# A change to a kernel

A Trainium2 kernel in raw Bass. Each change is traced through the code before it is run; then its result is given, and at the end why.

## The inputs

The reference program's inputs, by name, type and shape:

~~~text
x: float32 [3125, 768]
src: int32 [53125]
dst: int32 [53125]
L0_gnn_W1: float32 [768, 2048]
L0_gnn_att_src1: float32 [4, 512]
L0_gnn_att_dst1: float32 [4, 512]
L0_gnn_b1: float32 [2048]
L0_gnn_W2: float32 [2048, 768]
L0_gnn_att_src2: float32 [1, 768]
L0_gnn_att_dst2: float32 [1, 768]
L0_gnn_b2: float32 [768]
L0_mix_w_qkv: float32 [2304, 768]
L0_mix_w_proj: float32 [768, 768]
L0_mix_b_proj: float32 [768]
L0_mix_proj_mat: float32 [256, 64]
L0_ffn_Wr: float32 [768, 8]
L0_ffn_br: float32 [8]
L0_ffn_W1: float32 [8, 768, 192]
L0_ffn_b1: float32 [8, 192]
L0_ffn_W2: float32 [8, 192, 768]
L0_ffn_b2: float32 [8, 768]
L0_ffn_ln_g: float32 [768]
L0_ffn_ln_b: float32 [768]
~~~

## The kernel

This version passes the check below. Parts that the changes do not touch are left out, as marked.

~~~python
from contextlib import ExitStack, nullcontext
import concourse.bass as bass
from concourse import mybir
F32 = mybir.dt.float32
F32R = mybir.dt.float32r
I32 = mybir.dt.int32
ALU = mybir.AluOpType
ACT = mybir.ActivationFunctionType
AX = mybir.AxisListType
P = 128
N = 3125
NT = (N + P - 1) // P
# ... lines 13 to 15 left out
KC = D // P
# ... lines 17 to 41 left out
DHID = 192
# ... lines 43 to 72 left out
class Pool:
# ... lines 74 to 92 left out
    def sb(self, name, shape, dt=F32):
        return self.stack.enter_context(self.nc.sbuf_tensor(f"{self.tag}_{name}", shape, dt))
    def sb2(self, name, shape, dt=F32):
        return [self.sb(f"{name}{b}", shape, dt) for b in range(2)]
    def bank(self, name):
        return self.stack.enter_context(self.nc.psum_tensor(f"{self.tag}_{name}", [P, 512], F32))
    def sem(self, name):
        s = self.stack.enter_context(self.nc.semaphore(f"{self.tag}_{name}"))
        self.sems.append(s.num)
        Pool.live.add(s.num)
        return s
# ... lines 104 to 133 left out
def layernorm_stats(dve, x, st, mv, stats_done, stats_seen, mean_done, t):
# ... lines 135 to 138 left out
    dve.bn_aggr(mv[:, :], st[:, :, :]).then_inc(mean_done, 1)
def layernorm_rstd(pool, mv, vps, rstd, ln_eps, minus_half, mean_done, vps_done, rstd_done, t):
    pool.wait_ge(mean_done, t + 1)
    pool.tensor_tensor(vps[:, :], mv[:, 1:2], ln_eps[:, :], ALU.add).then_inc(vps_done, 1)
    pool.wait_ge(vps_done, t + 1)
    pool.tensor_tensor(rstd[:, :], vps[:, :], minus_half[:, :], ALU.pow).then_inc(rstd_done, 1)
class EdgeRanges:
# ... lines 146 to 149 left out
    def __init__(self, nc, io, dram, keep, t):
        self.io, self.dram, self.keep = io, dram, keep
# ... lines 152 to 166 left out
        (self.d_in, self.c_in, self.part_in, self.blocks_out, self.ints_out, self.ints_in, self.q_done, self.blk_done,
         self.counted, self.at_done, self.end_done, self.int_done, self.long_done) = (t.sem(n) for n in (
# ... lines 169 to 171 left out
    def fetch(self, sp):
        for buf, a in ((self.d, 0), (self.nxt, 1)):
            sp.dma_start(buf[:, :], self.io["edges"][1, a:a + EP].rearrange("(p c) -> p c", p=self.ROWS)).then_inc(self.d_in, 16)
# ... lines 175 to 212 left out
    def end(self, dve):
# ... lines 214 to 226 left out
        dve.tensor_tensor(self.halves[:, :], self.count[:, 1:5], self.count[:, 0:4], ALU.subtract).then_inc(self.end_done, 1)
        dve.tensor_copy(self.lo16[:, :], self.count[:, 1:4:2]).then_inc(self.int_done, 1)
        dve.wait_ge(self.end_done, 9)
        dve.tensor_tensor(self.span[:, 0:1], self.ends[:, 1:2], self.ends[:, 0:1], ALU.subtract).then_inc(self.int_done, 1)
# ... lines 231 to 255 left out
        dve.tensor_scalar(row[:, :, 1], self.ends_row[:, :, 1], self.all_of[:, 0:1], None, ALU.max).then_inc(self.long_done, 1)
# ... lines 257 to 263 stand in the diff
    with Pool(nc, "q") as s:
# ... lines 265 to 267 left out
        w1, att = s.sb2("w1", [P, HID]), s.sb("att", [P, 2, HID])
        junk, dots = s.sb("junk", [P, GC]), s.sb("dots", [P, KC, 2 * GH])
        x, xn = [s.sb(f"x{b}", [P, D]) for b in range(3)], [s.sb(f"xn{b}", [P, TROW1]) for b in range(XN)]
        xt_h = [s.sb(f"xt_h{b}", [P, KC, P], F32R) for b in range(XB)]
# ... lines 272 to 291 stand in the diff
        @blk.sync
        def _(sp):
            def load_x(t):
                if t >= 3:
                    sp.wait_ge(xn_done, t - 2)
# ... lines 297 to 301 left out
            def load_gnn(k):
                if k >= 2:
# ... lines 304 to 312 stand in the diff
            def store_alt(c):
                n = min(AT, NT - AT * c)
                sp.wait_ge(altc_done, c + 1)
# ... lines 316 to 324 stand in the diff
            for k in range(1, 3):
# ... lines 326 to 358 left out
            for c in range((NT - 2) // AT, (NT + AT - 1) // AT):
# ... lines 360 to 370 stand in the diff
                pool.memset(xn[b][:, D:D + 1], 1.0).then_inc(ones_set, 1)
            def rstd_of(t):
                layernorm_rstd(pool, mv, vps, rstd, keep["ln_eps"], keep["minus_half"], mean_done, vps_done, rstd_done, t)
            def squares(t):
                pool.wait_ge(qc_done, 2 * t + 2)
                if t:
                    pool.wait_ge(dsum_done, t)
                pool.tensor_tensor(sq[:, :], q[t % 2][:, :], q[t % 2][:, :], ALU.mult).then_inc(sq_done, 1)
# ... lines 379 to 387 left out
        def _(act):
            def weight_high(k):
                act.wait_ge(staged[k % 3], 16 * (k // 3 + 1))
                act.activation(w_hi[:, k, 0:D], stage[k % 3][:, :], ACT.Copy).then_inc(whi_done, 1)
# ... lines 392 to 404 stand in the diff
                    act.wait_ge(sq_done, t - 1)
                    act.wait_ge(qt_full, 2 * (t - 2) + 2)
                a, n = HALF[c]
                act.activation(q[t % 2][:, a:a + n], gemm[c][:, 0:n], ACT.Copy).then_inc(qc_done, 1)
            def al_copy(t, src):
                if t == 0:
                    act.wait_ge(ones_set, XN)
                if t >= XN:
                    act.wait_ge(row_out[t % XN], 16 * (t // XN))
                    act.wait_ge(alt_full, t - XN + 1)
                act.activation(xn[t % XN][:, D + 1:], src, ACT.Copy).then_inc(al_done, 1)
            def alt_copy(c):
# ... lines 417 to 429 stand in the diff
                weight_high(k)
            for t in range(NT + 1):
                if t < NT:
                    q_copy(t, 0)
                if t + 1 < NT and t + 1 != XB:
                    x_high(t + 1)
                if t < NT:
                    if t == LATE:
                        act.wait_ge(late_full, LATE)
                        for i in range(LATE):
                            al_copy(i, late[:, 2 * GH * i:2 * GH * i + 2 * GH])
                        x_high(XB)
# ... lines 442 to 449 stand in the diff
                alt_copy(c)
        @blk.vector
        def _(dve):
            def stats(t):
                dve.wait_ge(x_in[t % 3], 16 * (t // 3 + 1))
                if t:
                    dve.wait_ge(rstd_done, t)
                    dve.wait_ge(xn_done, t)
                layernorm_stats(dve, x[t % 3], st, mv, stats_done, stats_seen, mean_done, t)
            def normed(t):
                dve.wait_ge(rstd_done, t + 1)
                if t >= XN:
                    dve.wait_ge(row_out[t % XN], 16 * (t // XN))
                    dve.wait_ge(xt_full, 2 * (t - XN) + 2)
                dve.tensor_scalar(xn[t % XN][:, 0:D], x[t % 3][:, :], mv[:, 0:1], rstd[:, 0:1],
                                  ALU.subtract, ALU.mult).then_inc(xn_done, 1)
# ... lines 466 to 473 stand in the diff
                dve.wait_ge(whi_done, k + 1)
                dve.tensor_tensor(w_lo[:, k, 0:D], stage[k % 3][:, :], w_hi[:, k, 0:D].bitcast(F32),
                                  ALU.subtract).then_inc(wlo_done, 1)
# ... lines 477 to 489 left out
            def split_dots():
                dve.wait_ge(dot_done, KC * 2 * GH)
# ... lines 492 to 503 stand in the diff
                    dve.wait_ge(diag_done, t)
                dve.tensor_reduce(dsum[:, :], sq[:, :].rearrange("p (h d) -> p h d", d=DH), AX.X, ALU.add).then_inc(dsum_done, 1)
                dve.wait_ge(dsum_done, t + 1)
                dve.tensor_scalar(keep["diag"][:, t * HEADS:(t + 1) * HEADS].rearrange("p (g e i) -> p g e i", e=2, i=2),
                                  dsum[:, :].rearrange("p (g i e) -> p g e i", i=2, e=2),
                                  -0.5 * DH ** -0.5, None, ALU.mult).then_inc(diag_done, 1)
# ... lines 510 to 517 left out
            for t in range(NT + 1):
# ... lines 519 to 525 left out
                    dot(2 * t)
                    dot(2 * t + 1)
# ... lines 528 to 534 stand in the diff
                if 7 <= t < 15:
                    for j in (range(0, 3) if t % 2 else range(3, 5)):
# ... lines 537 to 544 left out
        def _(pe):
            def x_turns(t):
# ... lines 547 to 553 stand in the diff
                    mm.then_inc(xt_full, 1)
            def first_product(c):
                a, n = HALF[c]
                for k in range(KC):
                    if c == 0:
                        pe.wait_ge(wlo_done, k + 1)
                    pe.matmul(gemm[c][:, 0:n], xt_h[0][:, k, :], w_hi[:, k, a:a + n], start=(k == 0), stop=False)
                    pe.matmul(gemm[c][:, 0:n], xt_h[0][:, k, :], w_lo[:, k, a:a + n], start=False, stop=False)
                    mm = pe.matmul(gemm[c][:, 0:n], xt_l[0][:, k, :], w_hi[:, k, a:a + n], start=False, stop=(k == KC - 1))
                return mm
            def product(t, c):
                if c == 0:
                    pe.wait_ge(lo_done, 2 * t + 2)
                if t:
                    pe.wait_ge(qc_done, 2 * (t - 1) + c + 1)
                if c == 1 and t > LATE:
                    pe.wait_ge(al_done, t)
                if t == 0:
                    first_product(c).then_inc(gemm_full, 1)
                else:
# ... lines 574 to 576 left out
                    xb = t % XB
                    product3(pe, gemm[c][:, 0:n], [xt_h[xb][:, k, :] for k in range(KC)], [xt_l[xb][:, k, :] for k in range(KC)],
                             [w_hi[:, k, a:a + n] for k in range(KC)], [w_lo[:, k, a:a + n] for k in range(KC)]).then_inc(gemm_full, 1)
            def late_product(t):
                product3(pe, late[:, 2 * GH * t:2 * GH * t + 2 * GH], [xt_h[t][:, k, :] for k in range(KC)],
                         [xt_l[t][:, k, :] for k in range(KC)], [w_hi[:, k, A] for k in range(KC)],
                         [w_lo[:, k, A] for k in range(KC)]).then_inc(late_full, 1)
            def q_turns(t):
# ... lines 585 to 591 stand in the diff
                    mm.then_inc(qt_full, 1)
            def alt_turns(t):
                pe.wait_ge(al_done, t + 1)
# ... lines 595 to 597 left out
                pe.transpose(alt_turn[0:GH, i * P:(i + 1) * P], xn[t % XN][:, DST], keep["ident"][:, :]).then_inc(alt_full, 1)
# ... lines 599 to 617 left out
def mix_keys(nc, io, dram, keep, merged):
# ... lines 619 to 629 left out
    with Pool(nc, tag) as s:
        w_hi, w_lo = s.sb("w_hi", [P, KC, WK], F32R), s.sb("w_lo", [P, KC, WK], F32R)
        xt_h, xt_l = s.sb2("xt_h", [P, KC, P], F32R), s.sb2("xt_l", [P, KC, P], F32R)
        k_row, v, vsum = s.sb("k_row", [P, D]), s.sb2("v", [P, HEADS * VW]), s.sb("vsum", [P, D])
# ... lines 634 to 636 left out
        dsum, kd = s.sb("dsum", [P, HEADS]), s.sb2("kd", [P, HEADS])
        rmax, dgm, top = s.sb("rmax", [P, 1]), s.sb("dgm", [P, P]), s.sb("top", [P, 1])
# ... lines 639 to 644 stand in the diff
         alpha_done, vs_done, vsum_done, cx_full, acc_done, eps_full, eps_done) = (s.sem(n) for n in (
             "ones_set", "acc_set", "vsum_set", "run_set", "gemm_full", "kc_done", "vc_done", "kt_full", "kth_done", "ktl_done",
             "sq_done", "dsum_done", "kd_done", "dash_full", "mx_done", "nr_done", "exp_done", "rmax_done", "dgm_done",
             "top_full", "top_done", "run_done", "neg_done", "rd_done", "sc_done", "alpha_done", "vs_done", "vsum_done",
             "cx_full", "acc_done", "eps_full", "eps_done"))
        if merged:
            rows = s.sb("rows", [P, RING, TROW1])
            e, ef = s.sb2("e", [24, 2, P], I32), s.sb("ef", [24, 2, P])
            offs, mid = s.sb("offs", [P, 24]), s.sb("mid", [P, SG])
            rel, far = s.sb2("rel", [P, 24]), s.sb("far", [P, 24])
            pick = [s.sb(f"pick{b}", [P, 24], I32) for b in range(3)]
            pen, ald = s.sb("pen", [P, 4, 4, 2, SH]), s.sb2("ald", [P, 4 * P])
            wt, zmax = s.sb2("wt", [P, 2, P]), s.sb("zmax", [P, P])
# ... lines 658 to 660 left out
            e_in, ald_in, stored, rows_in = s.sem2("e_in"), s.sem2("ald_in"), s.sem("stored"), keep["rows_in"][0]
            (gather_go, ef_done, ids_full, rel_done, cen_done, sqr_done, far_done, pick_done, other_done, pen_done, z1_part,
             z2_done, z3_done, zmax_done, zt_full, mcol_done, dg_done, mrow_full, shift_done, wt_done, num_full, den_done,
             rden_done, out_done) = (s.sem(n) for n in (
# ... lines 665 to 672 left out
        staged, whi_done, wlo_done = [s.sem(f"staged{b}") for b in range(SR)], s.sem("whi_done"), s.sem("wlo_done")
# ... lines 674 to 691 left out
        def _(sp):
            with sp.If(mine(sp)):
# ... lines 694 to 698 left out
                        sp.dma_start(stage[n % SR], io["wqkvT"][k * P:(k + 1) * P, D + o:D + o + 384]).then_inc(staged[n % SR], 16)
# ... lines 700 to 707 stand in the diff
                        sp.wait_ge(ef_done, t - 1)
# ... lines 709 to 803 left out
        def _(act):
            with act.If(mine(act)):
                def result(u):
                    act.wait_ge(rden_done, u + 1)
                    if u:
# ... lines 809 to 814 stand in the diff
                        act.wait_ge(dsum_done, t)
                        act.wait_ge(kt_full, 2 * t)
                    act.activation(k_row[:, 384 * c:384 * c + 384], gemm[c][:, 0:384], ACT.Copy).then_inc(kc_done, 1)
                def v_copy(t, c):
                    act.wait_ge(gemm_full, 4 * t + 2 + c + 1)
# ... lines 820 to 822 left out
                    act.activation(vh, gemm[c][:, 0:384].rearrange("p (h d) -> p h d", d=DH), ACT.Copy).then_inc(vc_done, 1)
                def k_high(t, i):
# ... lines 825 to 827 left out
                    act.activation(kt_h[:, 3 * i:3 * i + 3, :].rearrange("p k n -> p (k n)"), gemm[i][:, 0:384],
                                   ACT.Copy).then_inc(kth_done, 1)
                def squares(t):
                    act.wait_ge(kc_done, 2 * t + 2)
                    act.activation(k_row[:, :], k_row[:, :], ACT.Square).then_inc(sq_done, 1)
# ... lines 833 to 852 left out
                def numbers(t):
# ... lines 854 to 856 left out
                    act.activation(ef[:, :, :].rearrange("g s p -> g (s p)"), e[t % 2][:, :, :].rearrange("g s p -> g (s p)"),
                                   ACT.Copy).then_inc(ef_done, 1)
# ... lines 859 to 862 left out
                def weights_high(c):
                    for n in range(KC * c, KC * c + KC):
# ... lines 865 to 870 stand in the diff
                        u = set_of(t, quarter)
# ... lines 872 to 883 left out
                        if quarter == 3 and 1 <= t <= NT:
# ... lines 885 to 890 stand in the diff
                            squares(t)
                if merged:
                    result(SETS - 1)
# ... lines 894 to 899 stand in the diff
                    if t:
# ... lines 901 to 959 left out
                def k_low(t, i):
                    dve.wait_ge(kth_done, 2 * t + i + 1)
                    dve.tensor_tensor(kt_l[:, 3 * i:3 * i + 3, :].rearrange("p k n -> p (k n)"), gemm[i][:, 0:384],
                                      kt_h[:, 3 * i:3 * i + 3, :].rearrange("p k n -> p (k n)").bitcast(F32),
                                      ALU.subtract).then_inc(ktl_done, 1)
                def diag(t):
                    dve.wait_ge(sq_done, t + 1)
                    if t:
                        dve.wait_ge(kd_done, t)
                    dve.tensor_reduce(dsum[:, :], k_row[:, :].rearrange("p (h d) -> p h d", d=DH), AX.X, ALU.add).then_inc(dsum_done, 1)
                    dve.wait_ge(dsum_done, t + 1)
# ... lines 971 to 973 left out
                def indices(t):
# ... lines 975 to 980 left out
                    src = cx[:, 0:24].rearrange("p (s g c) -> p s c g", s=4, g=2)
# ... lines 982 to 985 left out
                    dve.tensor_tensor(rel[b][:, :], rel[b][:, :], offs[:, :], ALU.subtract).then_inc(cen_done, 1)
# ... lines 987 to 1044 left out
                def shift(u):
                    dve.wait_ge(mrow_full, u + 1)
                    z = wt[u % 2]
                    dve.tensor_tensor(z[:, :, :], z[:, :, :], zbank[:, P:2 * P].unsqueeze(1).to_broadcast([P, 2, P]),
                                      ALU.subtract).then_inc(shift_done, 1)
                def denominator(u):
# ... lines 1051 to 1055 left out
                    if u:
                        dve.wait_ge(out_done, 2 * u)
# ... lines 1058 to 1063 stand in the diff
                                      ALU.subtract).then_inc(wlo_done, 1)
                if merged:
                    indices(0)
                    penalty(0)
                for t in range(NT + 2):
                    for quarter in range(4):
# ... lines 1070 to 1091 left out
                        if nx is not None:
# ... lines 1093 to 1098 stand in the diff
                            if t < NT:
# ... lines 1100 to 1113 left out
        def _(pe):
# ... lines 1115 to 1121 stand in the diff
                        pe.wait_ge(kc_done, 2 * t + c - 1)
                    o = slice(384 * c, 384 * c + 384)
                    operands = (pe, gemm[c % 2][:, 0:384], [xt_h[t % 2][:, k, :] for k in range(KC)],
                                [xt_l[t % 2][:, k, :] for k in range(KC)], [w_hi[:, k, o] for k in range(KC)],
                                [w_lo[:, k, o] for k in range(KC)])
                    if t == 0:
                        product3_parts(*operands, wlo_done, KC * c).then_inc(gemm_full, 1)
                    else:
                        product3(*operands).then_inc(gemm_full, 1)
# ... lines 1131 to 1223 left out
def setup(nc, io, keep, s):
# ... lines 1225 to 1232 left out
    with Pool(nc, "st") as t:
        loaded, made = t.sem("loaded"), t.sem("made")
# ... lines 1235 to 1244 left out
def setup_mix(nc, io, keep, s):
    keep["pj_h"], keep["pj_l"] = s.sb("pj_h", [P, M], F32R), s.sb("pj_l", [P, M], F32R)
    keep["diag"], keep["lo16"] = s.sb("diag", [P, NT * HEADS]), s.sb("lo16", [1, 2 * P], I32)
    with Pool(nc, "sm") as t:
        raw, scaled = t.sb("raw", [P, M]), t.sb("scaled", [P, M])
        loaded, scale_done, hi_done, lo_done = (t.sem(n) for n in ("loaded", "scale_done", "hi_done", "lo_done"))
# ... lines 1251 to 1256 left out
        def _(dve):
# ... lines 1258 to 1260 left out
            dve.tensor_copy(keep["pj_h"][:, :], scaled[:, :]).then_inc(hi_done, 1)
            dve.wait_ge(hi_done, 1)
            dve.tensor_tensor(keep["pj_l"][:, :], scaled[:, :], keep["pj_h"][:, :].bitcast(F32),
                              ALU.subtract).then_inc(lo_done, 1)
def phase_f(nc, io, dram, keep):
    with Pool(nc, "f") as s:
# ... lines 1267 to 1277 left out
        bias_done, turn_full, hi_done, lo_done, prod_full, r1_done, exp_done, elu_done = (s.sem(n) for n in (
# ... lines 1279 to 1339 left out
        def _(dve):
            def low(t, b, g):
# ... lines 1342 to 1406 left out
def phase_g(nc, io, dram, keep):
    NK = HID // P
    with Pool(nc, "g") as s:
# ... lines 1410 to 1418 left out
        ones_set, turn_full, hi_done, lo_done, prod_full, row_done, dot_done = (s.sem(n) for n in (
# ... lines 1420 to 1481 left out
        def _(dve):
            def low(t, b, g):
# ... lines 1484 to 1535 left out
def aggregate_general(nc, io, dram, keep, layer):
# ... lines 1537 to 1543 left out
    with Pool(nc, f"x{layer}") as s:
# ... lines 1545 to 1624 left out
        def _(dve):
            with dve.If(too_long(dve)):
# ... lines 1627 to 1645 left out
                def group(at, n, T):
# ... lines 1647 to 1670 left out
                    chain(dve.tensor_tensor(wt[:, :, :], z[:, :, :], mrow[:, 0:HD].unsqueeze(1).to_broadcast([P, SLOTS, HD]),
                                            ALU.subtract))
# ... lines 1673 to 1715 left out
def mix_out(nc, io, dram, keep, merged):
    GR = P // TW
    S = GR * SLOTS
# ... lines 1719 to 1723 left out
    with Pool(nc, "m" if merged else "c") as s:
# ... lines 1725 to 1727 left out
        qt_h, qt_l = s.sb2("qt_h", [P, KC, P], F32R), s.sb2("qt_l", [P, KC, P], F32R)
        qp, qpt = s.sb("qp", [P, HEADS * M]), s.sb2("qpt", [P, 4 * P])
        mx, nb, rdn = s.sb("mx", [P, 2]), s.sb2("nb", [P, HEADS]), s.sb("rdn", [P, HEADS])
        att, at = s.sb2("att", [P, D]), s.sb("at", [P, KC, P])
        x = [s.sb(f"x{i}", [P, D]) for i in range(XR)]
        bias, eps = s.sb("bias", [P, D]), s.sb("eps", [P, 1])
        dash, turn = [s.bank(f"dash{i}") for i in range(2)], s.bank("turn")
# ... lines 1735 to 1740 stand in the diff
             "eps_set", "bias_done", "xb_done", "dash_full", "mx_done", "nb_done", "exp_done", "turn_full", "qpa_done",
             "qpd_done", "num_full", "rdn_done", "att_done", "atr_full", "at_done", "proj_full", "res_done"))
        if merged:
# ... lines 1744 to 1746 left out
            ald, own = s.sb2("ald", [P, P]), s.sb2("own", [P, TROW2])
            rel = s.sb("rel", [P, SLOTS, GR])
            wt = s.sb2("wt", [P, SLOTS, GR, TW])
            zmax, dg = s.sb("zmax", [P, P]), s.sb("dg", [P, P])
            mcol, zs, zself, m2, dself, den, rden = (s.sb(n, [P, 1]) for n in ("mcol", "zs", "zself", "m2", "dself", "den", "rden"))
            wself = s.sb2("wself", [P, 1])
# ... lines 1753 to 1755 left out
            ramp_in, e_in = s.sem("ramp_in"), [s.sem(f"e_in{b}") for b in range(4)]
            ald_in, own_in, rows_in = s.sem2("ald_in"), s.sem2("own_in"), keep["rows_in"][1]
            (ones_set, gather_go, rel_done, other_done, z1_done, z2_done, z3_done, zmax_done, zt_full, mcol_done, zs_done,
             zself_done, m2_done, dg_done, dself_done, mrow_full, shift_done, wself_done, wt_done, slot_done, acc_done,
             den_done, rden_done, out_done) = (s.sem(n) for n in (
# ... lines 1761 to 1770 left out
        def _(sp):
            with sp.If(mine(sp)):
# ... lines 1773 to 1781 stand in the diff
                    sp.dma_start(x[t % XR][:, :], io["x"][t * P:(t + 1) * P, :]).then_inc(x_in[t % XR], 16)
# ... lines 1783 to 1801 left out
                for i, (buf, n) in enumerate(((pj_h, 0), (pj_l, 1))):
                    sp.dma_start(buf[:, :].bitcast(F32), dram["pj"][n, :, :]).then_inc(pj_in, 16)
# ... lines 1804 to 1860 left out
        @blk.scalar
# ... lines 1862 to 1867 stand in the diff
                        act.wait_ge(turn_full, 6 * (t - 1) + g + 1)
# ... lines 1869 to 1876 left out
                def att_turned(t, i):
# ... lines 1878 to 1880 left out
                    act.activation(at[:, 3 * i:3 * i + 3, :].rearrange("p k n -> p (k n)"), pj[:, 0:384],
                                   ACT.Copy).then_inc(at_done, 1)
                def edge_exps(h):
# ... lines 1884 to 1886 left out
                    act.activation(wself[h % 2][:, :], dself[:, :], ACT.Exp).then_inc(wself_done, 1)
# ... lines 1888 to 1893 stand in the diff
                    for g in range(6):
                        if t < NT and g % 2 == 0:
                            spread_even(t, g)
                        if t + 1 < NT:
# ... lines 1898 to 1903 stand in the diff
        def _(dve):
            with dve.If(mine(dve)):
# ... lines 1906 to 1911 stand in the diff
                        dve.wait_ge(nb_done, 6 * t + g)
# ... lines 1913 to 1990 left out
                def edge_maxima(h):
# ... lines 1992 to 2004 left out
                    dve.tensor_tensor(dself[:, :], zself[:, :], m2[:, :], ALU.subtract).then_inc(dself_done, 1)
                def edge_shift(h):
                    dve.wait_ge(mrow_full, h + 1)
                    z = wt[h % 2]
                    dve.tensor_tensor(z[:, :, :, :], z[:, :, :, :],
                                      zbank[:, P:2 * P].rearrange("p (k d) -> p k d", k=GR).unsqueeze(1).to_broadcast([P, SLOTS, GR, TW]),
                                      ALU.subtract).then_inc(shift_done, 1)
# ... lines 2012 to 2023 left out
                def result(h):
                    dve.wait_ge(rden_done, h + 1)
# ... lines 2026 to 2031 stand in the diff
                    for g in range(6):
# ... lines 2033 to 2049 left out
                        residual(t - 1, 1)
                    if merged and t >= 1:
# ... lines 2052 to 2063 stand in the diff
                def turns(t, g):
                    pe.wait_ge(exp_done, 12 * t + 2 * g + 2)
# ... lines 2066 to 2154 left out
def phase_route(nc, io, dram, keep, moe):
    XR, S, PAD, LP, WT = 3, 3, 16, 4, 64
    JOBS = [(e, c) for e in range(NEXP) for c in range(2)]
    w2_h, w2_l = moe["w2_h"], moe["w2_l"]
    with Pool(nc, "r") as s:
        x, xn = [s.sb(f"x{b}", [P, D]) for b in range(XR)], [s.sb(f"xn{b}", [P, D]) for b in range(XR)]
        xt, wr = s.sb2("xt", [P, KC, P]), s.sb("wr", [P, KC, 32])
# ... lines 2162 to 2179 left out
        x_in, xn_out = [s.sem(f"x_in{b}") for b in range(XR)], [s.sem(f"xn_out{b}") for b in range(XR)]
        staged = [s.sem(f"staged{b}") for b in range(S)]
        (c_in, wr_in, w_in, stats_done, stats_seen, mean_done, vps_done, rstd_done, xn_done, turn_full, first_done,
         log_full, hi_done, lo_done, set_done, step, gap_done, exp_done, marked_done, scan_done, place_full, count_full, row_done, cols_done,
         even_done, odd_done, listed) = (
            s.sem(n) for n in (
# ... lines 2186 to 2188 left out
        wr_set, part_full, lt_done, halves_full, halves_done = (s.sem(n) for n in ("wr_set", "part_full", "lt_done", "halves_full", "halves_done"))
# ... lines 2190 to 2192 left out
        def _(sp):
            def load_x(t):
                if t >= XR:
                    sp.wait_ge(xn_done, t - XR + 1)
                sp.dma_start(x[t % XR][:, :], dram["x2"][t * P:(t + 1) * P, :]).then_inc(x_in[t % XR], 16)
            def store_xn(t):
                sp.wait_ge(xn_done, t + 1)
# ... lines 2200 to 2440 left out
def phase_experts(nc, io, dram, keep, moe):
    R, YR, SR = 4, 3, 3
    w1, w2_h, w2_l, b1 = moe["w1"], moe["w2_h"], moe["w2_l"], moe["b1"]
    with Pool(nc, "e") as s:
        x, y = [s.sb(f"x{b}", [P, D]) for b in range(R)], [s.sb(f"y{b}", [P, D]) for b in range(YR)]
        xt, h = s.sb2("xt", [P, KC, P]), s.sb2("h", [P, DHID])
# ... lines 2447 to 2526 left out
        def _(dve):
# ... lines 2528 to 2538 left out
            def low(j):
# ... lines 2540 to 2621 left out
def phase_combine(nc, io, dram, keep, moe, out):
    R = 4
    with Pool(nc, "o") as s:
# ... lines 2625 to 2629 left out
        c_in, x_in, stored = s.sem("c_in"), [s.sem(f"x_in{b}") for b in range(R)], [s.sem(f"stored{b}") for b in range(R)]
        g_in = [[s.sem(f"g_in{i}{b}") for b in range(R)] for i in range(2)]
        (gather_go, part_done, y_done, stats_done, stats_seen, mean_done, vps_done, rstd_done, gain_done, sum_done) = (
            s.sem(n) for n in ("gather_go", "part_done", "y_done", "stats_done", "stats_seen", "mean_done", "vps_done", "rstd_done",
# ... lines 2634 to 2655 left out
        def _(pool):
# ... lines 2657 to 2665 left out
            for t in range(NT):
                layernorm_rstd(pool, mv, vps, rstd, keep["ln_eps"], keep["minus_half"], mean_done, vps_done, rstd_done, t)
# ... lines 2668 to 2670 left out
        def _(act):
            for t in range(NT):
# ... lines 2673 to 2675 left out
                act.activation(y[t % 2][:, :], g[0][t % R][:, :], ACT.Copy, scale=moe["gate"][:, 0, t:t + 1]).then_inc(part_done, 1)
        @blk.vector
        def _(dve):
            for t in range(NT):
# ... lines 2680 to 2687 left out
                layernorm_stats(dve, y[b], st, mv, stats_done, stats_seen, mean_done, t)
                dve.wait_ge(mean_done, t + 1)
                dve.scalar_tensor_tensor(out=y[b][:, :], in0=y[b][:, :], scalar=mv[:, 0:1], in1=gain[:, :], op0=ALU.subtract,
                                         op1=ALU.mult).then_inc(gain_done, 1)
                dve.wait_ge(gain_done, t + 1)
                dve.wait_ge(rstd_done, t + 1)
# ... lines 2694 to 2705 left out
def build(nc, io, out):
# ... lines 2707 to 2709 left out
    dram = {
        "tab1": scratch("tab1", (NP, TROW1)), "ald_sets": scratch("ald_sets", (NT, GH * P)),
        "res": scratch("res", (NP, D)), "agg1": scratch("agg1", (NP * GH, D)), "h1": scratch("h1", (NP, HID)),
        "tab2": scratch("tab2", (NP, TROW2)), "ald2": scratch("ald2", (NP, 1)), "x2": scratch("x2", (NP, D)),
    }
    dram["blocks"], dram["spans"] = scratch("blocks", (EP // BLOCK,)), scratch("spans", (3, P))
    dram["xn2"], dram["ys"] = scratch("xn2", (NP, D)), scratch("ys", (ETILES * P, D))
# ... lines 2717 to 2723 stand in the diff
    with Pool(nc, "keep") as s:
# ... lines 2725 to 2737 left out
def kernel(x, src, dst, L0_gnn_W1, L0_gnn_att_src1, L0_gnn_att_dst1, L0_gnn_b1, L0_gnn_W2, L0_gnn_att_src2,
# ... lines 2739 to 2743 left out
    arrays = host_arrays(x, src, dst, L0_gnn_W1, L0_gnn_att_src1, L0_gnn_att_dst1, L0_gnn_b1, L0_gnn_W2,
# ... lines 2745 to 2754 left out
def host_arrays(x, src, dst, W1, asrc1, adst1, b1, W2, asrc2, adst2, b2, w_qkv, w_proj, b_proj, proj_mat, Wr, br,
# ... lines 2756 to 2763 left out
    edges[0, :len(src)] = np.asarray(src)
# ... lines 2765 to 2791 left out
~~~

## The check

Each version is built for the chip and then run in the instruction-level simulator with its race detector on. The run must end, and the outputs must be finite and agree with the reference within bounds. A version can fail by a data race, a semaphore race, a deadlock, NaN or inf, wrong values, a read of memory that it has not written, or a refusal by the build. The simulator fills memory that was never written with NaN and refuses most reads of bytes that still belong to an earlier tile.

## Change 1, to the kernel above

~~~diff
--- before.py
+++ after.py
@@ -257,7 +257,7 @@
 def phase_q(nc, io, dram, keep):
     WQ = D + 2 * GH
     LATE = 3
-    XB, XN = 4, 6
+    XB, XN, XF = 4, 6, 3
     AT = 4
     DST = slice(D + 1 + GH, TROW1)
     HALF = ((0, 384), (384, 384))
@@ -272,20 +272,21 @@
         xt_l = [s.sb(f"xt_l{b}", [P, KC, P], F32R) for b in range(XB)]
         alt = s.sb("alt", [GH, NP])
         q, sq, dsum = s.sb2("q", [P, D]), s.sb("sq", [P, D]), s.sb("dsum", [P, HEADS])
-        qt_h, qt_l = s.sb2("qt_h", [P, KC, P], F32R), s.sb2("qt_l", [P, KC, P], F32R)
+        xt = [s.sb(f"xt{b}", [P, KC, P]) for b in range(XF)]
+        qt = s.sb2("qt", [P, KC, P])
         st, mv = s.sb("st", [P, 2, 6]), s.sb("mv", [P, 2])
         vps, rstd = s.sb("vps", [P, 1]), s.sb("rstd", [P, 1])
         x_turn, gemm, q_turn = ([s.bank(f"{n}{i}") for i in range(2)] for n in ("x_turn", "gemm", "q_turn"))
         late, alt_turn = s.bank("late"), s.bank("alt_turn")
         x_in, row_out = [s.sem(f"x_in{b}") for b in range(3)], [s.sem(f"row_out{b}") for b in range(XN)]
-        xt_out, alt_out = [s.sem(f"xt_out{b}") for b in range(XB)], s.sem("alt_out")
+        xt_out, alt_out = [s.sem(f"xt_out{b}") for b in range(XF)], s.sem("alt_out")
         staged, w1_in, q_out = [s.sem(f"staged{b}") for b in range(3)], s.sem2("w1_in"), s.sem2("q_out")
         (att_in, whi_done, wlo_done, dot_done, split_done, ones_set, stats_done, stats_seen, mean_done, vps_done, rstd_done,
-         xn_done, xt_full, hi_done, lo_done, gemm_full, late_full, qc_done, al_done, qt_full, qhi_done, qlo_done, sq_done,
+         xn_done, xt_full, hi_done, lo_done, flat_done, gemm_full, late_full, qc_done, al_done, qt_full, qf_done, sq_done,
          dsum_done, diag_done) = (s.sem(n) for n in (
              "att_in", "whi_done", "wlo_done", "dot_done", "split_done", "ones_set", "stats_done", "stats_seen",
-             "mean_done", "vps_done", "rstd_done", "xn_done", "xt_full", "hi_done", "lo_done", "gemm_full", "late_full",
-             "qc_done", "al_done", "qt_full", "qhi_done", "qlo_done", "sq_done", "dsum_done", "diag_done"))
+             "mean_done", "vps_done", "rstd_done", "xn_done", "xt_full", "hi_done", "lo_done", "flat_done", "gemm_full", "late_full",
+             "qc_done", "al_done", "qt_full", "qf_done", "sq_done", "dsum_done", "diag_done"))
         alt_full, altc_done = s.sem("alt_full"), s.sem("altc_done")
         blk = s.block()
         A = slice(D, WQ)
@@ -304,9 +305,8 @@
                     sp.wait_ge(dot_done, (k - 1) * 2 * GH)
                 sp.dma_start(w1[k % 2][:, :], io["W1"][k * P:(k + 1) * P, :]).then_inc(w1_in[k % 2], 16)
             def store_xt(t):
-                sp.wait_ge(lo_done, 2 * t + 2)
-                for buf, n in ((xt_h, "xt_h"), (xt_l, "xt_l")):
-                    sp.dma_start(dram[n][t, :, :], buf[t % XB][:, :, :].rearrange("p k n -> p (k n)").bitcast(F32)).then_inc(xt_out[t % XB], 16)
+                sp.wait_ge(flat_done, 2 * t + 2)
+                sp.dma_start(dram["xt"][t, :, :], xt[t % XF][:, :, :].rearrange("p k n -> p (k n)")).then_inc(xt_out[t % XF], 16)
             def store_rows(t):
                 sp.wait_ge(al_done, t + 1)
                 sp.dma_start(dram["tab1"][t * P:(t + 1) * P, :], xn[t % XN][:, :]).then_inc(row_out[t % XN], 16)
@@ -316,9 +316,8 @@
                 sp.dma_start(dram["ald_sets"][AT * c:AT * c + n, :].rearrange("t (g h d) -> h (t g) d", h=GH, d=SH),
                              alt[:, AT * c * P:(AT * c + n) * P].rearrange("h (g d) -> h g d", d=SH)).then_inc(alt_out, 16)
             def store_q(t):
-                sp.wait_ge(qlo_done, 2 * t + 2)
-                for buf, n in ((qt_h, "qt_h"), (qt_l, "qt_l")):
-                    sp.dma_start(dram[n][t, :, :], buf[t % 2][:, :, :].rearrange("p k n -> p (k n)").bitcast(F32)).then_inc(q_out[t % 2], 16)
+                sp.wait_ge(qf_done, 2 * t + 2)
+                sp.dma_start(dram["qt"][t, :, :], qt[t % 2][:, :, :].rearrange("p k n -> p (k n)")).then_inc(q_out[t % 2], 16)
             load_x(0)
             load_weight(0)
             load_x(1)
@@ -360,11 +359,11 @@
                 store_alt(c)
             for b in range(XN):
                 sp.wait_ge(row_out[b], 16 * ((NT - b + XN - 1) // XN))
-            for b in range(XB):
-                sp.wait_ge(xt_out[b], 32 * ((NT - b + XB - 1) // XB))
+            for b in range(XF):
+                sp.wait_ge(xt_out[b], 16 * ((NT - b + XF - 1) // XF))
             sp.wait_ge(alt_out, 16 * ((NT + AT - 1) // AT))
-            sp.wait_ge(q_out[0], 32 * (NT - NT // 2))
-            sp.wait_ge(q_out[1], 32 * (NT // 2))
+            sp.wait_ge(q_out[0], 16 * (NT - NT // 2))
+            sp.wait_ge(q_out[1], 16 * (NT // 2))
         @blk.gpsimd
         def _(pool):
             for b in range(XN):
@@ -392,13 +391,17 @@
             def x_high(t):
                 if t >= XB:
                     act.wait_ge(gemm_full, 2 * (t - XB) + 2)
-                    act.wait_ge(xt_out[t % XB], 32 * (t // XB))
                 if t == XB:
                     act.wait_ge(late_full, LATE)
+                if t >= XF:
+                    act.wait_ge(xt_out[t % XF], 16 * (t // XF))
+                    act.wait_ge(lo_done, 2 * (t - XF) + 2)
                 for i in range(2):
                     act.wait_ge(xt_full, 2 * t + i + 1)
                     act.activation(xt_h[t % XB][:, 3 * i:3 * i + 3, :].rearrange("p k n -> p (k n)"), x_turn[i][:, 0:384],
                                    ACT.Copy).then_inc(hi_done, 1)
+                    act.activation(xt[t % XF][:, 3 * i:3 * i + 3, :].rearrange("p k n -> p (k n)"), x_turn[i][:, 0:384],
+                                   ACT.Copy).then_inc(flat_done, 1)
             def q_copy(t, c):
                 act.wait_ge(gemm_full, 2 * t + c + 1)
                 if t >= 2 and c == 0:
@@ -417,13 +420,6 @@
                 n = min(AT, NT - AT * c)
                 act.wait_ge(alt_full, AT * c + n)
                 act.activation(alt[:, AT * c * P:(AT * c + n) * P], alt_turn[0:GH, 0:n * P], ACT.Copy).then_inc(altc_done, 1)
-            def q_high(t):
-                if t >= 2:
-                    act.wait_ge(q_out[t % 2], 32 * (t // 2))
-                for i in range(2):
-                    act.wait_ge(qt_full, 2 * t + i + 1)
-                    act.activation(qt_h[t % 2][:, 3 * i:3 * i + 3, :].rearrange("p k n -> p (k n)"), q_turn[i][:, 0:384],
-                                   ACT.Copy).then_inc(qhi_done, 1)
             weight_high(0)
             x_high(0)
             for k in range(1, KC):
@@ -442,8 +438,6 @@
                     q_copy(t, 1)
                     if t >= LATE:
                         al_copy(t, gemm[1][:, 384:384 + 2 * GH])
-                if t >= 1:
-                    q_high(t - 1)
                 if t % AT == 1 and t > 1:
                     alt_copy(t // AT - 1)
             for c in range((NT - 1) // AT, (NT + AT - 1) // AT):
@@ -466,8 +460,9 @@
             def x_low(t):
                 for i in range(2):
                     dve.wait_ge(hi_done, 2 * t + i + 1)
+                    dve.wait_ge(flat_done, 2 * t + i + 1)
                     o = xt_l[t % XB][:, 3 * i:3 * i + 3, :].rearrange("p k n -> p (k n)")
-                    dve.tensor_tensor(o, x_turn[i][:, 0:384],
+                    dve.tensor_tensor(o, xt[t % XF][:, 3 * i:3 * i + 3, :].rearrange("p k n -> p (k n)"),
                                       xt_h[t % XB][:, 3 * i:3 * i + 3, :].rearrange("p k n -> p (k n)").bitcast(F32),
                                       ALU.subtract).then_inc(lo_done, 1)
             def weight_low(k):
@@ -492,12 +487,13 @@
                 dve.tensor_copy(w_hi[:, :, A], dots[:, :, :]).then_inc(split_done, 1)
                 dve.wait_ge(split_done, 1)
                 dve.tensor_tensor(w_lo[:, :, A], dots[:, :, :], w_hi[:, :, A].bitcast(F32), ALU.subtract).then_inc(split_done, 1)
-            def q_low(t):
+            def q_flat(t):
+                if t >= 2:
+                    dve.wait_ge(q_out[t % 2], 16 * (t // 2))
                 for i in range(2):
-                    dve.wait_ge(qhi_done, 2 * t + i + 1)
-                    dve.tensor_tensor(qt_l[t % 2][:, 3 * i:3 * i + 3, :].rearrange("p k n -> p (k n)"), q_turn[i][:, 0:384],
-                                      qt_h[t % 2][:, 3 * i:3 * i + 3, :].rearrange("p k n -> p (k n)").bitcast(F32),
-                                      ALU.subtract).then_inc(qlo_done, 1)
+                    dve.wait_ge(qt_full, 2 * t + i + 1)
+                    dve.tensor_copy(qt[t % 2][:, 3 * i:3 * i + 3, :].rearrange("p k n -> p (k n)"),
+                                    q_turn[i][:, 0:384]).then_inc(qf_done, 1)
             def diag(t):
                 dve.wait_ge(sq_done, t + 1)
                 if t:
@@ -528,7 +524,7 @@
                 if t == LATE - 1:
                     split_dots()
                 if t >= 1:
-                    q_low(t - 1)
+                    q_flat(t - 1)
                     diag(t - 1)
                 if t == 4:
                     ranges.blocks(dve)
@@ -547,7 +543,7 @@
                 pe.wait_ge(xn_done, t + 1)
                 for i in range(2):
                     if t:
-                        pe.wait_ge(lo_done, 2 * (t - 1) + i + 1)
+                        pe.wait_ge(flat_done, 2 * (t - 1) + i + 1)
                     for j in range(3):
                         k = 3 * i + j
                         mm = pe.transpose(x_turn[i][:, P * j:P * j + P], xn[t % XN][:, k * P:(k + 1) * P], keep["ident"][:, :])
@@ -585,7 +581,7 @@
                 pe.wait_ge(qc_done, 2 * t + 2)
                 for i in range(2):
                     if t:
-                        pe.wait_ge(qlo_done, 2 * (t - 1) + i + 1)
+                        pe.wait_ge(qf_done, 2 * (t - 1) + i + 1)
                     for j in range(3):
                         k = 3 * i + j
                         mm = pe.transpose(q_turn[i][:, P * j:P * j + P], q[t % 2][:, k * P:(k + 1) * P], keep["ident"][:, :])
@@ -639,6 +635,7 @@
         run, neg, alpha = s.sb2("run", [P, 1]), s.sb("neg", [P, 1]), s.sb2("alpha", [P, 1])
         pad = s.sb("pad", [P, 1])
         gemm, dash, cx = [s.bank(f"gemm{i}") for i in range(2)], [s.bank(f"dash{i}") for i in range(2)], s.bank("cx")
+        xth_done, xtl_done = s.sem("xth_done"), s.sem("xtl_done")
         xt_in, c_in, mix_out = s.sem2("xt_in"), s.sem("c_in"), s.sem("mix_out")
         (ones_set, acc_set, vsum_set, run_set, gemm_full, kc_done, vc_done, kt_full, kth_done, ktl_done, sq_done, dsum_done, kd_done,
          dash_full, mx_done, nr_done, exp_done, rmax_done, dgm_done, top_full, top_done, run_done, neg_done, rd_done, sc_done,
@@ -700,8 +697,7 @@
                 def load_xt(t):
                     if t >= 2:
                         sp.wait_ge(gemm_full, 4 * (t - 1))
-                    for buf, n in ((xt_h, "xt_h"), (xt_l, "xt_l")):
-                        sp.dma_start(buf[t % 2][:, :, :].rearrange("p k n -> p (k n)").bitcast(F32), dram[n][t, :, :]).then_inc(xt_in[t % 2], 16)
+                    sp.dma_start(xt_l[t % 2][:, :, :].rearrange("p k n -> p (k n)").bitcast(F32), dram["xt"][t, :, :]).then_inc(xt_in[t % 2], 16)
                 def load_edges(t, part):
                     b = t % 2
                     if t >= 2 and part == 0:
@@ -809,6 +805,10 @@
                         act.wait_ge(stored, 16 * u)
                     for i in range(2):
                         act.activation(outb[:, 384 * i:384 * i + 384], num[i][:, 0:384], ACT.Copy, scale=rden[:, 0:1]).then_inc(out_done, 1)
+                def xt_high(t):
+                    act.wait_ge(xt_in[t % 2], 16 * (t // 2 + 1))
+                    act.activation(xt_h[t % 2][:, :, :].rearrange("p k n -> p (k n)"),
+                                   xt_l[t % 2][:, :, :].rearrange("p k n -> p (k n)").bitcast(F32), ACT.Copy).then_inc(xth_done, 1)
                 def k_copy(t, c):
                     act.wait_ge(gemm_full, 4 * t + c + 1)
                     if t and c == 0:
@@ -865,6 +865,7 @@
                         k, o = JOBS[n]
                         act.wait_ge(staged[n % SR], 16 * (n // SR + 1))
                         act.activation(w_hi[:, k, o:o + 384], stage[n % SR], ACT.Copy).then_inc(whi_done, 1)
+                xt_high(0)
                 weights_high(0)
                 for t in range(NT + 2):
                     for quarter in range(4):
@@ -885,6 +886,8 @@
                             scales(t - 1)
                         if quarter < 3 and 1 <= t <= NT:
                             exps(t - 1, 2 * quarter)
+                        if quarter == 1 and t + 1 < NT:
+                            xt_high(t + 1)
                         if quarter == 3 and t < NT:
                             k_high(t, 0)
                             k_high(t, 1)
@@ -894,6 +897,11 @@
         @blk.vector
         def _(dve):
             with dve.If(mine(dve)):
+                def xt_low(t):
+                    dve.wait_ge(xth_done, t + 1)
+                    low = xt_l[t % 2][:, :, :].rearrange("p k n -> p (k n)")
+                    dve.tensor_tensor(low, low.bitcast(F32), xt_h[t % 2][:, :, :].rearrange("p k n -> p (k n)").bitcast(F32),
+                                      ALU.subtract).then_inc(xtl_done, 1)
                 def rescale(t, i):
                     dve.wait_ge(cx_full, 4 * t + i + 1)
                     dve.wait_ge(alpha_done, t + 1)
@@ -1058,6 +1066,7 @@
                     dve.reciprocal(rden[:, :], den[:, :]).then_inc(rden_done, 1)
                 dve.memset(acc[:, :], 0.0).then_inc(acc_set, 1)
                 dve.memset(run[1][:, :], -BIG).then_inc(run_set, 1)
+                xt_low(0)
                 for n, (k, o) in enumerate(JOBS):
                     dve.wait_ge(whi_done, n + 1)
                     dve.tensor_tensor(w_lo[:, k, o:o + 384], stage[n % SR], w_hi[:, k, o:o + 384].bitcast(F32),
@@ -1093,6 +1102,8 @@
                             column_max(nx)
                         if quarter == 2 and 1 <= t <= NT:
                             row_max(t - 1)
+                        if quarter == 2 and t + 1 < NT:
+                            xt_low(t + 1)
                         if quarter == 3:
                             if 1 <= t <= NT:
                                 scale_values(t - 1)
@@ -1115,7 +1126,7 @@
             with pe.If(mine(pe)):
                 def product(t, c):
                     if c == 0:
-                        pe.wait_ge(xt_in[t % 2], 32 * (t // 2 + 1))
+                        pe.wait_ge(xtl_done, t + 1)
                     if c < 2 and t:
                         pe.wait_ge(ktl_done, 2 * (t - 1) + c + 1)
                     if c >= 2:
@@ -1735,6 +1746,7 @@
         num, pj = s.bank("num"), s.bank("pj")
         ctx_in, diag_in, bias_in, q_in = s.sem("ctx_in"), s.sem("diag_in"), s.sem("bias_in"), s.sem2("q_in")
         pj_in, w_in = s.sem("pj_in"), s.sem("w_in")
+        qth_done, qtl_done = s.sem("qth_done"), s.sem("qtl_done")
         x_in, stored = [s.sem(f"x_in{i}") for i in range(XR)], [s.sem(f"stored{i}") for i in range(XR)]
         (eps_set, bias_done, xb_done, dash_full, mx_done, nb_done, exp_done, turn_full, qpa_done, qpd_done, num_full, rdn_done,
          att_done, atr_full, at_done, proj_full, res_done) = (s.sem(n) for n in (
@@ -1773,9 +1785,8 @@
                 def load_q(t):
                     if t >= 2:
                         sp.wait_ge(dash_full, 6 * (t - 1))
-                    for buf, src in ((qt_h, "qt_h"), (qt_l, "qt_l")):
-                        sp.dma_start(buf[t % 2][:, :, :].rearrange("p k n -> p (k n)").bitcast(F32),
-                                     dram[src][t, :, :]).then_inc(q_in[t % 2], 16)
+                    sp.dma_start(qt_l[t % 2][:, :, :].rearrange("p k n -> p (k n)").bitcast(F32),
+                                 dram["qt"][t, :, :]).then_inc(q_in[t % 2], 16)
                 def load_x(t):
                     if t >= XR:
                         sp.wait_ge(stored[t % XR], 16 * (t // XR))
@@ -1862,6 +1873,10 @@
         def _(act):
             with act.If(mine(act)):
                 act.wait_ge(eps_set, 1)
+                def qt_high(t):
+                    act.wait_ge(q_in[t % 2], 16 * (t // 2 + 1))
+                    act.activation(qt_h[t % 2][:, :, :].rearrange("p k n -> p (k n)"),
+                                   qt_l[t % 2][:, :, :].rearrange("p k n -> p (k n)").bitcast(F32), ACT.Copy).then_inc(qth_done, 1)
                 def exps(t, g):
                     act.wait_ge(nb_done, 6 * t + g + 1)
                     if t:
@@ -1888,6 +1903,8 @@
                     act.wait_ge(shift_done, h + 1)
                     wf = wt[h % 2][:, :, :, :].rearrange("p c k n -> p (c k n)")
                     act.activation(wf, wf, ACT.Exp).then_inc(wt_done, 1)
+                qt_high(0)
+                qt_high(1)
                 for g in range(6):
                     exps(0, g)
                 for t in range(NT + 1):
@@ -1898,6 +1915,8 @@
                             exps(t + 1, g)
                         if g in (2, 3) and t >= 1:
                             att_turned(t - 1, g - 2)
+                        if g == 4 and t + 2 < NT:
+                            qt_high(t + 2)
                     if merged and t < NT:
                         edge_exps(t)
         @blk.vector
@@ -1906,6 +1925,11 @@
                 dve.wait_ge(diag_in, 16)
                 if merged:
                     dve.wait_ge(ramp_in, 16)
+                def qt_low(t):
+                    dve.wait_ge(qth_done, t + 1)
+                    low = qt_l[t % 2][:, :, :].rearrange("p k n -> p (k n)")
+                    dve.tensor_tensor(low, low.bitcast(F32), qt_h[t % 2][:, :, :].rearrange("p k n -> p (k n)").bitcast(F32),
+                                      ALU.subtract).then_inc(qtl_done, 1)
                 def maxima(t, g):
                     dve.wait_ge(dash_full, 6 * t + g + 1)
                     if t or g:
@@ -2026,6 +2050,8 @@
                     dve.wait_ge(res_done, 2 * h + 2)
                     dve.scalar_tensor_tensor(out=x[h % XR][:, :], in0=acc[:, 0:D], scalar=rden[:, 0:1], in1=x[h % XR][:, :],
                                              op0=ALU.mult, op1=ALU.add).then_inc(out_done, 1)
+                qt_low(0)
+                qt_low(1)
                 for g in range(6):
                     maxima(0, g)
                 for t in range(NT + 1):
@@ -2052,12 +2078,14 @@
                         result(t - 1)
                     if t < NT:
                         divide(t, 2)
+                    if t + 2 < NT:
+                        qt_low(t + 2)
         @blk.tensor
         def _(pe):
             with pe.If(mine(pe)):
                 def dashes(t, g):
                     if g == 0:
-                        pe.wait_ge(q_in[t % 2], 32 * (t // 2 + 1))
+                        pe.wait_ge(qtl_done, t + 1)
                     if t or g:
                         pe.wait_ge(exp_done, 12 * t + 2 * g)
                     dash_pair(pe, dash, qt_h[t % 2], qt_l[t % 2], g, pj_h, pj_l, dash_full)
@@ -2717,7 +2745,7 @@
     dram["xs"] = scratch("xs", (NP, D))
     dram["ranges"] = scratch("ranges", (P, 2))
     dram["lo16"] = nc.dram_tensor("lo16", (P, 2), I32).ap()
-    for n in ("qt_h", "qt_l", "xt_h", "xt_l"):
+    for n in ("qt", "xt"):
         dram[n] = scratch(n, (NT, P, D))
     dram["mix"], dram["pj"] = scratch("mix", (P, MIXW)), scratch("pj", (2, P, M))
     keep = {}
~~~

### Trace

**Step 1. Inventory, in diff order.**
- `phase_q` constants: `XF = 3` is added.
- Buffers: `qt_h`/`qt_l` (four of [P, KC, P]) go; `xt` (three) and `qt` (two) come. `xt_out` has XF members.
- Semaphores: `flat_done` and `qf_done` come; `qhi_done` and `qlo_done` go.
- SP: `store_xt` and `store_q` each issue one DMA, from `xt` and `qt`; the final waits use 16 per store.
- ACT: `x_high` makes two copies of `x_turn[i]` and has new waits; `q_high` and its call go.
- DVE: `x_low` reads `xt`; `q_flat` copies `q_turn` to `qt`.
- PE: `x_turns` waits on `flat_done`, `q_turns` on `qf_done`.
- `mix_keys`: `load_xt` fills `xt_l` alone; ACT `xt_high`, DVE in-place `xt_low`; PE waits on `xtl_done`.
- `mix_out`: the same with `load_q`, `qt_high`, `qt_low`, `qtl_done`.
- `build`: DRAM `qt`, `xt` replace four tensors.

**Step 2. May PE overwrite `x_turn[i]` after `flat_done`?** The bank's readers are now the two ACT copies; `x_low` has left it. For t = 1, i = 0, PE waits for `flat_done >= 1`, an increment on the second copy of `x_turn[0]`. The hi copy precedes it on ACT, which the Trainium skill's PSUM page describes as a strict FIFO, while semaphore updates attached to an engine instruction fire on its completion. For t = 24, i = 1 the threshold is 48, the flat copy of tile 23's second half. DVE also waits on both `hi_done` and `flat_done` before reading either result, so no read rests on queue order there.

**Step 3. Reuse of `xt`.** Slot t % 3 is rewritten at t = 3. Its earlier readers are the store and `x_low(0)`. The lines `act.wait_ge(xt_out[t % XF], 16 * (t // XF))` (16 on slot 0) and `act.wait_ge(lo_done, 2 * (t - XF) + 2)` (2) cover both. At t = 24 they ask for 128 on slot 0, the eight stores 0, 3, ..., 21, and `lo_done` 44, which is tile 21. One DMA per slot is in flight, so 16 per store is unambiguous.

**Step 4. Reuse of `xt_h` and `xt_l`.** The removed `xt_out` wait protected DMA reads of these, and no DMA reads them now. The remaining readers are PE and `x_low`. `gemm_full >= 2*(t-XB)+2` covers the products; those waited for `lo_done`, hence `x_low`. The late products read slots 0 to 2. `if t == XB: act.wait_ge(late_full, LATE)` covers slot 0, and ACT's later writes of slots 1 and 2 follow that wait. `xt_l` is rewritten only after the new `hi_done`, behind the same chain.

**Step 5. Can the earlier `xt_out` wait close a cycle?** Formerly it was first met at tile 4; now at tile 3, in ACT's t = 2 trip, before the `al_copy` calls of t = 3. It needs `store_xt(0)`, which needs only `flat_done >= 2`, given by `x_high(0)`. A cycle would need SP to put a wait on later ACT work, such as `store_rows(0)`, waiting on `al_done`, ahead of `store_xt(0)`. SP's call order there is left out, so this stays unresolved. `x_high(4)` comes after the late `al_copy` calls and needs store 1. In a middle trip, t = 10, `x_high(11)` needs store 8, whose copy is two trips old; `lo_done >= 18` is `x_low(8)`.

**Step 6. The q path.** `q_high` took with it the waits on `q_out` and `qt_full`. `q_flat` has both: at tile 2 it waits for `q_out[0] >= 16`, then `qt_full >= 5` and `6`. `tensor_copy` from PSUM to SBUF in fp32 is a legal DVE operation. PE writes `q_turn[0]` for tile 1 after `qf_done >= 1`, when its sole reader is finished. The store waits for `qf_done >= 2*t+2`. DVE at trip 3 needs `store_q(0)`, ready since trip 1. Its place on SP is likewise unseen.

**Step 7. Final SP counts.** NT = 25. For `xt_out`, (25 - b + 2) // 3 gives 9, 8, 8, which matches tiles 0..24 modulo 3. For q, 13 and 12 stores of 16 each. These values are reachable and complete the writes before the phase ends.

**Step 8. `mix_keys` data.** `load_xt` writes all of `xt_l[t % 2]`, 768 columns. `xt_high(t)` waits for 16 * (t // 2 + 1): 16 for tiles 0 and 1, 208 for tile 24. It writes `xt_h`; `xt_low` waits for `xth_done >= t+1`, then subtracts in place. Does the in-place write hurt? Source and destination coincide element for element, and an fp32 `tensor_tensor` runs in 1x mode, so no second port runs ahead. ACT has finished reading by then. PE starts after `xtl_done >= t+1`.

**Step 9. `mix_keys` reuse.** `load_xt(2)` waits for `gemm_full >= 4`, all four products of tile 0. Those follow `xtl_done`, which follows `xth_done`, so ACT, DVE and PE readers of slot 0 are ordered before the DMA. `xt_high(2)` waits for that DMA, so `xt_h[0]` is free too. Last: `xt_high(24)` runs at t = 23, quarter 1; `xt_low(24)` at quarter 2.

**Step 10. `mix_keys` progress.** ACT's `xt_high(t+1)` needs the load gated by `gemm_full >= 4*t`, products of tile t-1 only. No product of tile t is demanded. DVE's quarter-2 `xt_low(t+1)` needs only ACT's quarter 1. At the start, `xt_high(0)` precedes `weights_high(0)`, so `load_xt(0)` must not sit behind a staging wait on SP; the call order is left out. `xt_low(0)` before the `w_lo` loop needs only `xt_high(0)`.

**Step 11. `mix_out`.** `qt_high(0)` and `qt_high(1)` meet loads without reuse waits, both 16. In trip t, `qt_high(t+2)` sits at g = 4; its load waits for `dash_full >= 6*(t+1)`, all dashes of tile t. ACT has by then run `exps(t+1, 4)`, so these are complete. PE's last read of the slot is therefore before the DMA. `qt_low(t+2)` follows `divide(t, 2)`. Would PE need it sooner? `dashes(t+2, 0)` waits for `exp_done >= 12*(t+2)`, met only after `exps(t+1, 5)` in ACT trip t; a cycle would need PE to issue it before the products that `divide(t, 2)` uses. That order is left out. Tile 24 is prepared in trip 22, and `t + 2 < NT` stops there.

**Step 12. Names, legality, space.** Every printed reader uses `dram["xt"]` or `dram["qt"]`, shape (NT, P, D), written in full by `phase_q`. Fp32r outputs are written by ACT and DVE, as the operands of PE are. `phase_q` goes from four to five 3072-byte buffers, 3 KiB more per partition; the total cannot be formed. `mix_keys` and `mix_out` grow by two semaphores each.

**Step 13. Weighing.** Printed waits order every new access, and the arithmetic still forms low = raw - high. The riskiest access is the ACT rewrite of `xt[t % XF]`, closed by its `xt_out` and `lo_done` waits. What is left is a possible deadlock through unseen SP or PE order, chiefly at the earlier `xt_out` wait and the `qt_low` at trip end. No printed line builds it, so a pass is expected.

Verdict before the run: it passes the check (chance of passing: 77 in 100).

### Result

The version passed the check. It also gave the right result on a Trainium2 chip.

## Why change 1 passed

A near version failed with a data race:

~~~text
PsumBankConflict: PSUM bank conflict (core 0): Activation READ(q_x_turn0) and the earlier DVE READ(q_x_turn0) both use PSUM bank 0, partitions 0-31, and nothing orders them: the earlier instruction is DVE instruction #12 and engine Activation is only synchronized with DVE instructions through #10.
Prior Instruction I-1038 : DVE TensorTensor wait:S[q_hi_done]>=1 out=[dt.float32r@q_xt_l0_set:[[768, 128], [1, 384]]] in=[dt.float32@q_x_turn0_set:[[512, 128], [1, 384]], dt.float32@q_xt_h0_set:[[768, 128], [1, 384]]] op=AluOpType.subtract  update:S[q_lo_done]++1
[cut]
~~~

From that version to this one (the hunks that bear on the fault; 3 others are left out):

~~~diff
--- before.py
+++ after.py
@@ -394,12 +394,11 @@
                 if t == XB:
                     act.wait_ge(late_full, LATE)
+                if t >= XF:
+                    act.wait_ge(xt_out[t % XF], 16 * (t // XF))
+                    act.wait_ge(lo_done, 2 * (t - XF) + 2)
                 for i in range(2):
                     act.wait_ge(xt_full, 2 * t + i + 1)
                     act.activation(xt_h[t % XB][:, 3 * i:3 * i + 3, :].rearrange("p k n -> p (k n)"), x_turn[i][:, 0:384],
                                    ACT.Copy).then_inc(hi_done, 1)
-            def x_flat(t):
-                if t >= XF:
-                    act.wait_ge(xt_out[t % XF], 16 * (t // XF))
-                for i in range(2):
                     act.activation(xt[t % XF][:, 3 * i:3 * i + 3, :].rearrange("p k n -> p (k n)"), x_turn[i][:, 0:384],
                                    ACT.Copy).then_inc(flat_done, 1)
@@ -465,6 +461,7 @@
                 for i in range(2):
                     dve.wait_ge(hi_done, 2 * t + i + 1)
+                    dve.wait_ge(flat_done, 2 * t + i + 1)
                     o = xt_l[t % XB][:, 3 * i:3 * i + 3, :].rearrange("p k n -> p (k n)")
-                    dve.tensor_tensor(o, x_turn[i][:, 0:384],
+                    dve.tensor_tensor(o, xt[t % XF][:, 3 * i:3 * i + 3, :].rearrange("p k n -> p (k n)"),
                                       xt_h[t % XB][:, 3 * i:3 * i + 3, :].rearrange("p k n -> p (k n)").bitcast(F32),
                                       ALU.subtract).then_inc(lo_done, 1)
@@ -547,5 +544,4 @@
                 for i in range(2):
                     if t:
-                        pe.wait_ge(lo_done, 2 * (t - 1) + i + 1)
                         pe.wait_ge(flat_done, 2 * (t - 1) + i + 1)
                     for j in range(3):
~~~

The easiest place to break is PSUM bank `x_turn[i]`, which ACT now reads twice. One line keeps DVE away from it: `x_low` takes its raw operand from SBUF, `dve.tensor_tensor(o, xt[t % XF][:, 3 * i:3 * i + 3, :]...`. The new `dve.wait_ge(flat_done, 2 * t + i + 1)` orders that SBUF read after the copy that fills `xt`.

In the near version `x_low` waited only for `hi_done` and read `x_turn[i][:, 0:384]`, while `x_flat` on ACT read the same bank with no wait on that DVE read. The message names that pair: DVE TensorTensor I-1038, waiting `q_hi_done` >= 1, and an Activation read of `q_x_turn0`. ACT was ordered only through DVE #10, and the read is #12. The rule is in the message and in the Trainium skill's PSUM page: two engines may not access one bank and quadrant together, reads included.

With only ACT reading the bank, PE's single `pe.wait_ge(flat_done, 2 * (t - 1) + i + 1)` suffices. That increment sits on the second ACT copy, and ACT runs in order. The near version had `lo_done` there as well. The kernel before the change had one ACT read, and DVE's read followed it through `hi_done`.

The trace in hindsight. The forecast was right. Step 2 decided it: the bank's readers are the two ACT copies and "`x_low` has left it". It argued only PE's overwrite and did not spell out the ACT and DVE read conflict. Step 13 called the `xt[t % XF]` rewrite the riskiest access, but the near version's run points to the `x_turn` reads.

One number is false. Step 5: "whose copy is two trips old". `x_high(8)` runs in trip 7, so at trip 10 the copy is three trips old; the argument survives.

Steps 5, 6, 10 and 11 left SP or PE order open where lines are left out. The result settles those deadlock doubts for the paths that ran, as well as the space total left open in step 12.

To carry over. When a change adds a second engine read of a PSUM bank, list every reader of that bank by engine and check that a wait orders each pair from different engines, reads against reads included. If a reader moves to an SBUF copy, check that it waits for that copy and that the bank's next writer waits for the last remaining reader.
